# A change to a kernel

A Trainium2 kernel in raw Bass. Each change is traced through the code before it is run; then its result is given, and at the end why.

## The inputs

From the reference program:

~~~python
kernel_name = 'mk_sandwich_d1_jaxref_r4_0b5ec1'
~~~

The reference program's inputs, by name, type and shape:

~~~text
L0_attn_inputs: float32 [4, 1024, 256]
L0_attn_ln1_scale: float32 [256]
L0_attn_ln1_bias: float32 [256]
L0_attn_wq: float32 [256, 16, 16]
L0_attn_wk: float32 [256, 16, 16]
L0_attn_wv: float32 [256, 16, 16]
L0_attn_wo: float32 [16, 16, 256]
L0_attn_ln2_scale: float32 [256]
L0_attn_ln2_bias: float32 [256]
L0_attn_w1: float32 [256, 1024]
L0_attn_b1: float32 [1024]
L0_attn_w2: float32 [1024, 256]
L0_attn_b2: float32 [256]
L0_ffn_gate_w: float32 [256, 8]
L0_ffn_sh_gate: float32 [256, 512]
L0_ffn_sh_up: float32 [256, 512]
L0_ffn_sh_down: float32 [512, 256]
L0_ffn_rt_gate: float32 [8, 256, 512]
L0_ffn_rt_up: float32 [8, 256, 512]
L0_ffn_rt_down: float32 [8, 512, 256]
~~~

## The kernel

This version passes the check below. Parts that the changes do not touch are left out, as marked.

~~~python
from contextlib import ExitStack
import concourse.bass as bass
from concourse import mybir
ALU = mybir.AluOpType
ACT = mybir.ActivationFunctionType
AX = mybir.AxisListType
F32 = mybir.dt.float32
I32 = mybir.dt.int32
U32 = mybir.dt.uint32
P = 128
B, S, D = 4, 1024, 256
H, DH, MLP = 16, 16, 1024
E, I = 8, 512
KC = D // P
TOK = B * S
STEP = 256
NS = TOK // STEP
NT = TOK // P
STEPS_PER_BATCH = S // STEP
VW = 32
VU = DH + 1
G = 4
NRT = NT + E - 1
EW = 2 * KC * I + (I // P) * D
EPS_OUTER, EPS_INNER, KERNEL_EPS = 1e-5, 1e-6, 1e-3
C_ID, C_CAUSAL, C_STRICT, C_ONES = 0, P, 2 * P, 3 * P
C_BLOCK = 4 * P
C_KEEP = C_BLOCK + 8 * VU
C_EREV = C_KEEP + NS
C_TILE = C_EREV + E
C_N = C_TILE + NRT * (E - 1)
def late(k, n):
    return not isinstance(k, int) or k >= n
def hold(eng, sem, value):
    eng.wait_ge(sem, value)
    eng.nop(nofuse=True)
class Chain:
    def __init__(self, eng, sem, per, rnd):
        self.eng, self.sem, self.base, self.n = eng, sem, rnd * per, 0
    def did(self, ins):
        self.n += 1
        ins.then_inc(self.sem, 1)
    def settle(self):
        self.eng.wait_ge(self.sem, self.base + self.n)
def build(nc, x, ln1s, ln1b, wq, wk, wv, wo, ln2s, ln2b, w1, b1, w2, b2, gw, shg, shu, shd, rtg, rtu, rtd, cst,
          h_d, xn_d, xt_d, xs_d, ysh_d, yr_d, out):
    with ExitStack() as ctx:
        def sb(name, shape, dt=F32):
            return ctx.enter_context(nc.sbuf_tensor(name, shape, dt))
        def sem(name):
            return ctx.enter_context(nc.semaphore(name))
        ew = sb("ew", [P, E, EW])
        first = ew[:, E - 2:E, :].rearrange("p e n -> p (e n)")
        wqkv_s = first[:, 0:KC * 3 * D].rearrange("p (c n) -> p c n", c=KC)
        o = KC * 3 * D
        wo_s = first[:, o:o + KC * D].rearrange("p (c n) -> p c n", c=KC)
        o += KC * D
        w1_s = first[:, o:o + KC * MLP].rearrange("p (c n) -> p c n", c=KC)
        o += KC * MLP
        w2_s = first[:, o:o + (MLP // P) * D].rearrange("p (c n) -> p c n", c=MLP // P)
        shw = sb("shw", [P, EW])
        def parts(w):
            return (w[:, 0:KC * I].rearrange("p (c n) -> p c n", c=KC),
                    w[:, KC * I:2 * KC * I].rearrange("p (c n) -> p c n", c=KC),
                    w[:, 2 * KC * I:EW].rearrange("p (c n) -> p c n", c=I // P))
        shg_s, shu_s, shd_s = parts(shw)
        gw_s = sb("gw_s", [P, KC, E])
        cols = sb("cols", [P, 4 * KC + MLP // P])
        ln1s_c, ln1b_c, ln2s_c, ln2b_c = (cols[:, i * KC:(i + 1) * KC] for i in range(4))
        b1_c = cols[:, 4 * KC:]
        b2_s = sb("b2_s", [P, D])
        cs = sb("cs", [P, C_TILE])
        ident = cs[:, C_ID:C_ID + P]
# ... lines 74 to 79 left out
        eps_o = sb("eps_o", [P, 2])
        eps_i = sb("eps_i", [P, 2])
        xin = [sb(f"xin{i}", [P, 2, D]) for i in range(2)]
        xr = sb("xr", [P, 2, D])
        xn = [sb(f"xn{i}", [P, 2, D]) for i in range(2)]
# ... lines 85 to 97 left out
        att = sb("att", [P, KC, STEP])
        x2 = sb("x2", [P, 2, D])
# ... lines 100 to 102 left out
        ht = sb("ht", [P, MLP // P, STEP])
        x3 = sb("x3", [P, 2, D])
        hh = [sb(f"hh{i}", [P, 2, D]) for i in range(2)]
        zrow = hh[0][:, 0, :]
        xm = [sb(f"xm{i}", [P, 2, D]) for i in range(2)]
        x3t = [sb(f"x3t{i}", [P, KC, STEP]) for i in range(2)]
# ... lines 109 to 114 stand in the diff
        score = sb("score", [P, NT])
        cnt = [sb(f"cnt{i}", [P, E]) for i in range(4)]
        cnt_i = sb("cnt_i", [P, E], I32)
        slot = sb("slot", [P, NT], U32)
        tcmp = x2[0:1, :, :].rearrange("p a n -> p (a n)")[:, 0:NRT * (E - 1)].rearrange("p (t e) -> p t e", t=NRT)
        tnum = z2[0:1, :, :].rearrange("p a n -> p (a n)")[:, 0:NRT * (E - 1)].rearrange("p (t e) -> p t e", t=NRT)
        eid_f = sb("eid_f", [1, NRT])
        eid = sb("eid", [1, NRT], I32)
        idx = [sb(f"idx{i}", [P, 2], U32) for i in range(2)]
        bank = [ctx.enter_context(nc.psum_tensor(f"bank{i}", [P, 512], F32)) for i in range(8)]
# ... lines 125 to 135 stand in the diff
        xv = x.rearrange("b (s u p) d -> (b s) p u d", u=2, p=P)
        outv = out.rearrange("b (s u p) d -> (b s) p u d", u=2, p=P)
        hv = h_d.rearrange("(s u p) d -> s p u d", u=2, p=P)
        xnv = xn_d.rearrange("(s u p) d -> s p u d", u=2, p=P)
# ... lines 140 to 146 stand in the diff
            return v[bass.ds(k, 1)].rearrange("a p d -> p (a d)")
        ysh = [xin[0], xin[1]]
        sg = [z, x1t, qt, kk]
        actt = [ht[:, 0:4, :], ht[:, 4:8, :]]
        xs_t = [att[:, 0, :], att[:, 1, :]]
# ... lines 152 to 155 left out
        y_r = [ot[0][:, 0:2, :].rearrange("p a n -> p (a n)"), ot[1][:, 0:2, :].rearrange("p a n -> p (a n)")]
        block = ctx.enter_context(nc.Block())
        @block.sync
        def _(sp):
# ... lines 160 to 192 stand in the diff
                    if late(k, 1):
                        sp.wait_ge(s_["pe_sc"], 8 * k)
                    for g in range(2):
                        for h in range(8):
                            r = slice(h * DH, (h + 1) * DH)
                            sp.dma_start(qx[r, g, :, h, :],
                                         qt[r, g, :].rearrange("p (u n) -> p u n", u=2)).then_inc(s_["expanded"], 16)
                if ahead:
                    hold(sp, s_["lnx"], 6 * (k + 1))
                    sp.dma_start(xin[par][:, :, :], pick(xv, k + 2)).then_inc(p_["xin_ld"][par], 16)
                if b:
                    hold(sp, s_["lny"], 14 * (k - 1))
                    sp.dma_start(pick(hv, k - 2), hh[par][:, :, :]).then_inc(p_["h_s"][par], 16)
                    sp.dma_start(pick(xnv, k - 2), xm[par][:, :, :]).then_inc(p_["xm_s"][par], 16)
                if m:
                    sp.dma_start(xr[:, :, :], pick(xv, k - 1)).then_inc(s_["xr_ld"], 16)
                if b:
                    hold(sp, s_["x3t_done"], k - 1)
# ... lines 211 to 234 stand in the diff
            def row_load(s, par):
                sp.dma_start(xn[par][:, :, :], pick(xnv, s)).then_inc(p_["xsl"][par], 16)
            def sh_store(s, par):
                hold(sp, s_["sh_y"], s + 1)
# ... lines 239 to 246 stand in the diff
                    hold(sp, s_["sh_g"], 4 * (s + 1))
                    sh_load(s + 2, par)
                    hold(sp, s_["sc_sc"], 4 * (s + 1))
                    row_load(s + 2, par)
# ... lines 251 to 253 left out
            for par in range(2):
                sp.wait_ge(p_["sct"][par], 16 * NT // 2)
            def r_load(t, par):
                sp.dma_start(xs_t[par], pick3(xsv, t)).then_inc(p_["rld"][par], 16)
# ... lines 258 to 275 stand in the diff
            sp.sem_inc(s_["fin_pool"], 1)
            def f_load(s, par):
                sp.dma_start(xin[par][:, :, :], pick(yshv, s)).then_inc(p_["fld"][par], 16)
                sp.dma_start(hh[par][:, :, :], pick(hv, s)).then_inc(p_["fld"][par], 16)
            for par in range(2):
                sp.wait_ge(p_["yst"][par], 16 * (NS // 2))
                f_load(par, par)
# ... lines 283 to 293 stand in the diff
        @block.gpsimd
        def _(pool):
            nc.gpsimd.memset(zrow, 0.0).then_inc(s_["zeroed"], 1)
            nc.gpsimd.memset(half[:, :], -0.5).then_inc(s_["small_c"], 1)
            nc.gpsimd.memset(eps_o[:, :], EPS_OUTER).then_inc(s_["small_c"], 1)
# ... lines 299 to 305 left out
            def rsqrt(which, eps, stats, n, rs, rnd):
                _, mv, ve, r = lns[which]
                pool.wait_ge(s_[stats], n)
                nc.gpsimd.tensor_tensor(ve[:, :], mv[:, :, 1], eps[:, :], ALU.add).then_inc(s_[rs], 1)
                pool.wait_ge(s_[rs], 2 * rnd + 1)
                nc.gpsimd.tensor_tensor(r[:, :], ve[:, :], half[:, :], ALU.pow).then_inc(s_[rs], 1)
            def step(k, par, f, b, ahead):
                if ahead:
                    rsqrt("x", eps_o, "lnx", 6 * (k + 1) + 4, "rs_x", k + 1)
                if b:
                    rsqrt("y", eps_o, "lny", 14 * (k - 2) + 5, "rs_y", k - 2)
                if ahead:
                    rsqrt("n", eps_i, "lnn", 6 * (k + 1) + 4, "rs_n", k + 1)
                if b:
                    rsqrt("h", eps_o, "lny", 14 * (k - 2) + 12, "rs_h", k - 2)
                if f:
# ... lines 322 to 334 stand in the diff
                for par in range(2):
                    step(2 * i + par, par, True, True, True)
            for k in range(NS - 2, NS):
# ... lines 338 to 340 left out
            pool.wait_ge(s_["zeroed"], 49)
            with pool.Fori(0, NS // 2) as i:
                for par in range(2):
                    hold(pool, s_["sc_sc"], 4 * (2 * i + par + 1))
                    for u in range(2):
                        nc.gpsimd.indirect_dma_start(
                            out=xs_d, out_offset=bass.IndirectOffsetOnAxis(ap=idx[par][:, u:u + 1], axis=0),
                            in_=xm[par][:, u, :], in_offset=None).then_inc(p_["sct"][par], 16)
            def gather(i, par):
                hold(pool, p_["idx_c"][par], i + 1)
                for u in range(2):
                    nc.gpsimd.indirect_dma_start(
                        out=xn[par][:, u, :], out_offset=None, in_=yr_d,
                        in_offset=bass.IndirectOffsetOnAxis(ap=idx[par][:, u:u + 1], axis=0)).then_inc(p_["gat"][par], 16)
            pool.wait_ge(s_["fin_pool"], 1)
            gather(0, 0)
            gather(0, 1)
# ... lines 358 to 367 stand in the diff
                if f:
                    act.wait_ge(s_["pe_zt"], k + 1)
                    if late(k, 1):
                        act.wait_ge(s_["pe_v"], k)
                    for c in range(KC):
                        ins = nc.scalar.activation(x1t[:, c, :], two(R0)[:, c, :], ACT.Identity,
                                                   bias=ln1b_c[:, c:c + 1], scale=ln1s_c[:, c:c + 1])
                    ins.then_inc(s_["x1t_done"], 1)
                    act.wait_ge(s_["pe_v"], k + 1)
                    if late(k, 1):
                        act.wait_ge(s_["pe_av"], 8 * k)
                        act.wait_ge(s_["pe_u"], 2 * k)
# ... lines 380 to 385 stand in the diff
                    for c in range(KC):
                        ins = nc.scalar.activation(y2t[:, c, :], two(R1)[:, c, :], ACT.Identity,
                                                   bias=ln2b_c[:, c:c + 1], scale=ln2s_c[:, c:c + 1])
                    ins.then_inc(s_["y2t_done"], 1)
                if f:
                    act.wait_ge(s_["pe_kt"], k + 1)
                    if late(k, 1):
                        act.wait_ge(s_["pe_sc"], 8 * k)
                    nc.scalar.activation(kt[:, :, :], two(R2), ACT.Copy).then_inc(s_["kt_done"], 1)
                if m:
                    if late(k, 2):
                        act.wait_ge(s_["pe_w2"], k - 1)
                    for j in range(4):
                        act.wait_ge(s_["pe_w1"], 4 * (k - 1) + j + 1)
# ... lines 400 to 403 left out
                        ins.then_inc(s_["gelu"], 1)
                if b:
                    act.wait_ge(s_["pe_x3t"], k - 2 + 1)
                    if late(k, 4):
                        act.wait_ge(p_["xt_s"][par], 16 * (i - 1))
                        act.wait_ge(s_["pe_log"], k - 3)
                    nc.scalar.activation(x3t[par][:, :, :], two(R1), ACT.Copy).then_inc(s_["x3t_done"], 1)
                if f:
                    for u in range(2):
                        act.wait_ge(s_["pe_av"], 8 * k + 4 * (u + 1))
                        if late(k, 1):
                            act.wait_ge(s_["pe_otr"], 2 * k)
                        nc.scalar.activation(ot[u][:, :, :].rearrange("p a n -> p (a n)"), (X, Y)[u][:, :],
                                             ACT.Copy).then_inc(s_["o_done"], 1)
                    act.wait_ge(s_["pe_att"], k + 1)
# ... lines 419 to 425 stand in the diff
            with act.Fori(2, NS // 2) as i:
                for par in range(2):
                    step(2 * i + par, i, par, True, True, True)
# ... lines 429 to 431 left out
            nc.scalar.activation(score[:, :], top[:, :], ACT.Sigmoid).then_inc(s_["route_act"], 1)
            def sh_up(s):
                for j in range(4):
                    act.wait_ge(s_["sh_g"], 4 * s + j + 1)
                    if late(s, 1):
                        act.wait_ge(s_["sh_act"], 4 * s - 4 + j + 1)
                    nc.scalar.activation(sg[j][:, 0, :], two(bank[j])[:, 0, :], ACT.Silu).then_inc(s_["sh_silu"], 1)
            def sh_down(s, i, par):
                act.wait_ge(s_["sh_down"], s + 1)
                if late(i, 1):
                    act.wait_ge(p_["yst"][par], 16 * i)
                nc.scalar.activation(ysh[par][:, :, :], two(bank[4 + par]), ACT.Copy).then_inc(s_["sh_y"], 1)
# ... lines 444 to 455 left out
            def r_xt(t, par):
# ... lines 457 to 461 left out
            def r_silu(t, par):
# ... lines 463 to 466 left out
            def r_y(t, i, par):
# ... lines 468 to 486 left out
        def _(dve):
            def stats(c, which, src):
                bs, mv, _, _ = lns[which]
                for u in range(2):
                    c.did(nc.vector.bn_stats(bs[:, u, :], src[:, u, :]))
                hold(dve, c.sem, c.base + c.n)
                for u in range(2):
                    c.did(nc.vector.bn_aggr(mv[:, u, :], bs[:, u, :]))
            def normalise(c, which, dst, src):
                _, mv, _, r = lns[which]
                for u in range(2):
                    c.did(nc.vector.tensor_scalar(dst[:, u, :], src[:, u, :], mv[:, u, 0:1], r[:, u:u + 1],
                                                  ALU.subtract, ALU.mult))
# ... lines 500 to 551 left out
            def state(k, u):
# ... lines 553 to 559 left out
                for g in range(2):
                    dst = sx[1 - u][:, g, :, 0:VU]
                    if u:
                        ins = nc.vector.scalar_tensor_tensor(out=dst, in0=su[:, g, :, :],
                                                             scalar=cs[:, bass.ds(C_KEEP + k, 1)], in1=block_mask,
                                                             op0=ALU.mult, op1=ALU.mult)
                    else:
                        ins = nc.vector.tensor_tensor(dst, su[:, g, :, :], block_mask, ALU.mult)
# ... lines 568 to 575 left out
            def norm(k, u):
# ... lines 577 to 588 left out
            def mid(k, par):
# ... lines 590 to 598 left out
                if late(k, 1):
                    dve.wait_ge(s_["pe_y2t"], k)
                normalise(c, "a", z2, x2)
            def step(k, i, par, f, b, ahead):
                if f:
                    dve.wait_ge(s_["pe_q"], k + 1)
                    if late(k, 1):
                        dve.wait_ge(s_["expanded"], 256 * k)
                        dve.wait_ge(s_["pe_av"], 8 * k)
                    nc.vector.tensor_scalar(qt[:, :, :], two(R1), 0.0, KERNEL_EPS, ALU.max, ALU.add).then_inc(s_["qt_done"], 1)
                    dve.wait_ge(s_["pe_k"], k + 1)
                    if late(k, 1):
                        dve.wait_ge(s_["pe_u"], 2 * k)
                    nc.vector.tensor_scalar(kk[:, :, :], two(R2), 0.0, KERNEL_EPS, ALU.max, ALU.add).then_inc(s_["kk_done"], 1)
# ... lines 613 to 625 left out
                if f:
                    state(k, 0)
                    mask(k, 0)
# ... lines 629 to 639 stand in the diff
                    norm(k, 1)
                    mid(k, par)
# ... lines 642 to 648 stand in the diff
            with dve.Fori(2, NS // 2 - 1) as i:
                for par in range(2):
                    step(2 * i + par, i, par, True, True, True)
            for k in range(NS - 2, NS):
# ... lines 653 to 658 stand in the diff
                c.settle()
            def over_e(a):
                return a.rearrange("p (t a) -> p t a", a=1).to_broadcast([P, NT, E])
            def over_t(a):
                return a.rearrange("p (a e) -> p a e", a=1).to_broadcast([P, NT, E])
            r0, r1, r2, r3 = (r[:, :, :] for r in rt)
            dve.wait_ge(s_["logit_done"], NS)
            do(nc.vector.tensor_reduce(top[:, :], logit[:, :, :], AX.X, ALU.max))
            do(nc.vector.tensor_tensor(r1, logit[:, :, :], over_e(top[:, :]), ALU.is_equal))
            do(nc.vector.tensor_tensor(r1, r1, over_t(erev), ALU.mult))
# ... lines 669 to 674 stand in the diff
            do(nc.vector.tensor_copy(r1, total))
            src, dst = rt[1], rt[2]
            d = 1
            while d < NT:
                nc.vector.tensor_copy(dst[:, 0:d, :], src[:, 0:d, :])
                do(nc.vector.tensor_tensor(dst[:, d:, :], src[:, d:, :], src[:, 0:NT - d, :], ALU.add))
# ... lines 681 to 686 stand in the diff
            a, b_ = cnt[1], cnt[2]
            do(nc.vector.tensor_copy(a[:, :], cnt[0][:, :]))
            d = 1
            while d < E:
                nc.vector.tensor_copy(b_[:, 0:d], a[:, 0:d])
                do(nc.vector.tensor_tensor(b_[:, d:], a[:, d:], a[:, 0:E - d], ALU.add))
# ... lines 693 to 700 left out
            do(nc.vector.tensor_reduce(rm[:, :], r3, AX.X, ALU.add))
            do(nc.vector.tensor_copy(slot[:, :], rm[:, :]))
            dve.wait_ge(s_["tnum_ld"], 16)
            do(nc.vector.tensor_tensor(tcmp, tnum,
                                       a[0:1, 0:E - 1].rearrange("p (a e) -> p a e", a=1).to_broadcast([1, NRT, E - 1]),
                                       ALU.is_ge))
# ... lines 707 to 730 stand in the diff
                    scale(2 * i + par, i, par)
            def r_att(t, par):
                dve.wait_ge(s_["r_at"], t + 1)
                if late(t, 2):
                    dve.wait_ge(s_["r_dn"], t - 1)
                nc.vector.tensor_copy(att_r[par][:, :, :], bank[4][:, :].rearrange("p (c n) -> p c n", c=4)).then_inc(s_["r_att"], 1)
            def r_act(t, par):
                dve.wait_ge(s_["r_silu"], t + 1)
                if late(t, 2):
                    dve.wait_ge(s_["r_at"], t - 1)
                nc.vector.tensor_tensor(act_r[par], sgr[par], bank[2 * par + 1][:, :], ALU.mult).then_inc(s_["r_act"], 1)
# ... lines 742 to 746 left out
            with dve.Fori(2, (NRT - 1) // 2) as i:
                for par in range(2):
                    r_att(2 * i + par - 2, par)
                    r_act(2 * i + par - 1, 1 - par)
            for t in (NRT - 3, NRT - 2):
                r_att(t, t % 2)
                r_act(t + 1, 1 - t % 2)
            r_att(NRT - 1, (NRT - 1) % 2)
            def put_idx(s, i, par):
# ... lines 756 to 788 stand in the diff
            def tile(a, c, u):
                return a[:, c, u * P:(u + 1) * P]
            def score(k, j):
                u, q = divmod(j, 4)
                g = q // 2
                if late(k, 1) or j >= 2:
                    pe.wait_ge(s_["masks"], 8 * k + j - 1)
                mm((S0, S1)[j % 2][:, :], tile(kt, g, u), qx[:, g, u, 4 * (q % 2):4 * (q % 2) + 4, :].rearrange("p h n -> p (h n)"),
                   start=True, stop=True).then_inc(s_["pe_sc"], 1)
            def attend(k, j, b):
                u, q = divmod(j, 4)
                o = (X, Y)[u]
                if q == 0:
                    pe.wait_ge(s_["state"], 2 * (2 * k + u)) if late(k, 1) or u else pe.wait_ge(s_["pool_c"], 4)
                    if u == 0:
                        if b:
                            pe.wait_ge(s_["lny"], 14 * (k - 2) + 1)
                        elif late(k, 1):
                            pe.wait_ge(s_["o_done"], 2 * k - 1)
                    else:
                        if b:
                            pe.wait_ge(s_["logit_done"], k - 1)
                        elif late(k, 1):
                            pe.wait_ge(s_["o_done"], 2 * k)
                pe.wait_ge(s_["masks"], 8 * k + j + 1)
# ... lines 814 to 819 left out
                ins.then_inc(s_["pe_av"], 1)
            def update(k, u):
                if late(k, 1) or u:
                    pe.wait_ge(s_["state"], 2 * (2 * k + u) - 1)
# ... lines 824 to 826 left out
                ins.then_inc(s_["pe_u"], 1)
# ... lines 828 to 832 left out
            def otr(k, u, m):
                pe.wait_ge(s_["o_done"], 2 * k + u + 1)
                if m:
                    pe.wait_ge(s_["gelu"], 4 * (k - 1) + 3 + u)
# ... lines 837 to 842 stand in the diff
                return ins
            def step(k, par, f, m, b):
                if f:
                    pe.wait_ge(s_["lnn"], 6 * (k + 1))
                    if late(k, 1):
                        pe.wait_ge(s_["norm"], 4 * k)
                    turn(two(R0), z).then_inc(s_["pe_zt"], 1)
                    pe.wait_ge(s_["x1t_done"], k + 1)
                    if late(k, 1):
                        pe.wait_ge(s_["att_done"], k)
# ... lines 853 to 856 left out
                    ins.then_inc(s_["pe_q"], 1)
# ... lines 858 to 865 left out
                if m:
                    pe.wait_ge(s_["lna"], 7 * k)
                    pe.wait_ge(s_["qt_done"], k + 1) if f else pe.wait_ge(s_["att_done"], k)
                    turn(two(R1), z2).then_inc(s_["pe_y2t"], 1)
                if f:
                    pe.wait_ge(s_["kk_done"], k + 1)
                    turn(two(R2), kk).then_inc(s_["pe_kt"], 1)
                if m:
                    pe.wait_ge(s_["y2t_done"], k)
                    for j in range(4):
                        if j == 0 and f:
                            pe.wait_ge(s_["vx_done"], k + 1)
                        if j == 2 and f:
                            pe.wait_ge(s_["kt_done"], k + 1)
                        if j == 3:
                            pe.wait_ge(s_["gelu"], 4 * (k - 1) + 1)
# ... lines 882 to 886 left out
                        ins.then_inc(s_["pe_w1"], 1)
                if b:
                    pe.wait_ge(s_["lny"], 14 * (k - 1))
                    if m:
                        pe.wait_ge(s_["gelu"], 4 * (k - 1) + 2)
                    turn(two(R1), xm[par]).then_inc(s_["pe_x3t"], 1)
                if f:
                    pe.wait_ge(s_["vx_done"], k + 1)
                    update(k, 0)
                    pe.wait_ge(s_["expanded"], 256 * (k + 1))
                    pe.wait_ge(s_["kt_done"], k + 1)
                    score(k, 0)
                    score(k, 1)
                if b:
                    pe.wait_ge(s_["x3t_done"], k - 1)
                    if f:
# ... lines 903 to 917 stand in the diff
                    attend(k, 7, b)
                    otr(k, 0, m)
                if m:
                    if f:
                        pe.wait_ge(s_["o_done"], 2 * k + 1)
                    pe.wait_ge(s_["gelu"], 4 * k)
# ... lines 924 to 926 left out
                if m:
                    w2_part(k - 1, 1).then_inc(s_["pe_w2"], 1)
                if f:
                    pe.wait_ge(s_["norm"], 4 * k + 4)
                    if b:
# ... lines 932 to 942 stand in the diff
                for par in range(2):
                    step(2 * i + par, par, True, True, True)
            step(NS, 0, False, True, True)
            step(NS + 1, 1, False, False, True)
            def sh_gate(s, i, par):
                pe.wait_ge(p_["sld"][par], 16 * (i + 1))
                for j in range(4):
                    if late(s, 1):
                        pe.wait_ge(s_["sh_act"], 4 * s - 4 + j + 1)
                    for a, w in enumerate((shg_s, shu_s)):
                        for c in range(KC):
                            ins = mm(two(bank[j])[:, a, :], w[:, c, j * P:(j + 1) * P], x3t[par][:, c, :],
                                     start=(c == 0), stop=(c == KC - 1))
                    ins.then_inc(s_["sh_g"], 1)
            def sh_out(s, par):
                pe.wait_ge(s_["sh_act"], 4 * s + 4)
                if late(s, 2):
                    pe.wait_ge(s_["sh_y"], s - 1)
                for u in range(2):
                    for n in range(I // P):
# ... lines 963 to 975 stand in the diff
            with pe.Fori(1, NS // 2 - 1) as i:
                for par in range(2):
                    sh_gate(2 * i + par + 1, i + par, 1 - par)
                    sh_out(2 * i + par, par)
            sh_gate(NS - 1, NS // 2 - 1, 1)
# ... lines 981 to 983 left out
            pe.wait_ge(s_["ex_w"], 16 * 3 * E)
            def r_turn(t, i, par):
                pe.wait_ge(p_["rld"][par], 16 * (i + 1))
                if late(t, 2):
                    pe.wait_ge(s_["r_xt"], t - 1)
                for c in range(KC):
                    ins = nc.tensor.transpose(bank[6 + par][:, c * P:(c + 1) * P], xs_t[par][:, c * P:(c + 1) * P], ident)
                ins.then_inc(s_["r_t"], 1)
            def weights(t):
                return ew[:, bass.ds(pe.value_load(eid[0:1, bass.ds(t, 1)], min_val=0, max_val=E - 1), 1), :].rearrange("p a n -> p (a n)")
            def r_gu(t, par):
                g, up, _ = parts(weights(t))
                pe.wait_ge(s_["r_xt"], t + 1)
                if late(t, 2):
                    pe.wait_ge(s_["r_act"], t - 1)
# ... lines 999 to 1001 left out
                ins.then_inc(s_["r_gu"], 1)
            def r_at(t, par):
# ... lines 1004 to 1009 left out
            def r_dn(t, par):
# ... lines 1011 to 1077 left out
~~~

## The check

Each version is built for the chip and then run in the instruction-level simulator with its race detector on. The run must end, and the outputs must be finite and agree with the reference within bounds. A version can fail by a data race, a semaphore race, a deadlock, NaN or inf, wrong values, a read of memory that it has not written, or a refusal by the build. The simulator fills memory that was never written with NaN and refuses most reads of bytes that still belong to an earlier tile.

## Change 1, to the kernel above

~~~diff
--- before.py
+++ after.py
@@ -109,6 +109,7 @@
         lns = {n: (sb("bs_" + n, [P, 2, 6]), sb("mv_" + n, [P, 2, 2]), sb("ve_" + n, [P, 2]), sb("rs_" + n, [P, 2]))
                for n in ("x", "n", "a", "y", "h")}
         logit = sb("logit", [P, NT, E])
+        lt = att[0:E, 0, :]
         top = sb("top", [P, NT])
         rt = [x2b[i // 2][:, i % 2, :].rearrange("p (t e) -> p t e", t=NT) for i in range(4)]
         rm = sb("rm", [P, NT])
@@ -125,11 +126,11 @@
         R0, R1, R2, S0, S1, X, Y, U = bank
         def two(b):
             return b[:, :].rearrange("p (a n) -> p a n", a=2)
-        names = ("w_load ones_set zeroed front_w x1t_done qt_done kk_done vx_done kt_done expanded masks o_done "
-                 "norm att_done y2t_done gelu x3t_done logit_done state pe_zt pe_q pe_k pe_v pe_y2t pe_kt pe_w1 pe_x3t pe_log pe_u pe_sc pe_av "
+        names = ("w_load ones_set zeroed sh_w c_load front_w x1t_done qt_done kk_done vx_done kt_done expanded masks o_done "
+                 "norm att_done y2t_done gelu x3t_done logit_done lt_done pe_lt state pe_zt pe_q pe_k pe_v pe_y2t pe_kt pe_w1 pe_x3t pe_log pe_u pe_sc pe_av "
                  "pe_otr pe_att pe_wo pe_w2 lnx lnn lna lny rs_x rs_n rs_a rs_y rs_h x2b_done "
                  "h_st xm_st xt_st xr_ld pool_c small_c route tnum_ld eid_done route_pe route_act sh_g sh_silu sh_act sh_down sh_y "
-                 "r_t r_xt r_gu r_silu r_act r_at r_att r_dn r_y ex_w front_free fin fin_pool sc_x sc_sc").split()
+                 "r_t r_xt r_gu r_silu r_act r_at r_att r_dn r_y ex_w front_free fin fin_a rs_xn fin_pool sc_x sc_sc").split()
         s_ = {n: sem(n) for n in names}
         par_names = "xin_ld h_s xm_s xt_s sld yst rld rst gat fld fst xsl idx_c sct".split()
         p_ = {n: [sem(f"{n}{i}") for i in range(2)] for n in par_names}
@@ -140,7 +141,7 @@
         yshv = ysh_d.rearrange("(s u p) d -> s p u d", u=2, p=P)
         xsv = xs_d.rearrange("(t p) d -> t p d", p=P)
         yrv = yr_d.rearrange("(t p) d -> t p d", p=P)
-        W_LOADS = 17
+        C_LOADS, W_LOADS = 6, 8
         def pick(v, k):
             return v[bass.ds(k, 1)].rearrange("a p u d -> p (a u) d")
         def pick3(v, k):
@@ -160,33 +161,34 @@
             def load_x(k, par, i):
                 sp.dma_start(xin[par][:, :, :], pick(xv, k)).then_inc(p_["xin_ld"][par], 16)
             load_x(0, 0, 0)
-            sp.dma_start(cs[:, :], cst[:, 0:C_TILE]).then_inc(s_["w_load"], 16)
-            for src, dst in ((ln1s, ln1s_c), (ln1b, ln1b_c), (ln2s, ln2s_c), (ln2b, ln2b_c), (b1, b1_c)):
+            sp.dma_start(cs[:, :], cst[:, 0:C_TILE]).then_inc(s_["c_load"], 16)
+            for src, dst in ((ln1s, ln1s_c), (ln1b, ln1b_c)):
+                with nc.allow_non_contiguous_dma(reason="a vector into a column per chunk"):
+                    sp.dma_start(dst, src.rearrange("(c p) -> p c", p=P)).then_inc(s_["c_load"], 16)
+            for i, w in enumerate((wq, wk, wv)):
+                sp.dma_start(wqkv_s[:, :, i * D:(i + 1) * D],
+                             w.rearrange("(c p) h m -> p c (h m)", p=P)).then_inc(s_["c_load"], 16)
+            load_x(1, 1, 0)
+            sp.dma_start(wo_s, wo.rearrange("h m d -> (h m) d").rearrange("(c p) d -> p c d", p=P)).then_inc(s_["w_load"], 16)
+            for src, dst in ((ln2s, ln2s_c), (ln2b, ln2b_c), (b1, b1_c)):
                 with nc.allow_non_contiguous_dma(reason="a vector into a column per chunk"):
                     sp.dma_start(dst, src.rearrange("(c p) -> p c", p=P)).then_inc(s_["w_load"], 16)
             sp.dma_start(b2_s[:, :], b2.rearrange("(a d) -> a d", a=1).to_broadcast([P, D])).then_inc(s_["w_load"], 16)
-            for i, w in enumerate((wq, wk, wv)):
-                sp.dma_start(wqkv_s[:, :, i * D:(i + 1) * D],
-                             w.rearrange("(c p) h m -> p c (h m)", p=P)).then_inc(s_["w_load"], 16)
-            sp.dma_start(wo_s, wo.rearrange("h m d -> (h m) d").rearrange("(c p) d -> p c d", p=P)).then_inc(s_["w_load"], 16)
-            sp.dma_start(w1_s, w1.rearrange("(c p) n -> p c n", p=P)).then_inc(s_["w_load"], 16)
-            sp.dma_start(w2_s, w2.rearrange("(c p) n -> p c n", p=P)).then_inc(s_["w_load"], 16)
-            sp.dma_start(gw_s[:, :, :], gw.rearrange("(c p) n -> p c n", p=P)).then_inc(s_["w_load"], 16)
-            for w, dst in ((shg, shg_s), (shu, shu_s), (shd, shd_s)):
-                sp.dma_start(dst, w.rearrange("(c p) n -> p c n", p=P)).then_inc(s_["w_load"], 16)
-            load_x(1, 1, 0)
-            sp.wait_ge(s_["zeroed"], 1)
-            n = NRT // 3
-            for j in range(3):
+            def later_weights():
+                sp.dma_start(w1_s, w1.rearrange("(c p) n -> p c n", p=P)).then_inc(s_["w_load"], 16)
+                sp.dma_start(w2_s, w2.rearrange("(c p) n -> p c n", p=P)).then_inc(s_["w_load"], 16)
+                sp.dma_start(gw_s[:, :, :], gw.rearrange("(c p) n -> p c n", p=P)).then_inc(s_["w_load"], 16)
+            def zero_rows(j):
+                n = NRT // 3
                 sp.dma_start(xs_d[j * n * P:(j + 1) * n * P, :].rearrange("(t p) d -> p t d", p=P),
                              zrow.rearrange("p (a d) -> p a d", a=1).to_broadcast([P, n, D])).then_inc(s_["zeroed"], 16)
+            def shared_load():
+                for w, dst in ((shg, shg_s), (shu, shu_s), (shd, shd_s)):
+                    sp.dma_start(dst, w.rearrange("(c p) n -> p c n", p=P)).then_inc(s_["sh_w"], 16)
             def expert_load(e):
-                g, u, d = parts(ew[:, e, :])
-                sp.dma_start(g, rtg[e].rearrange("(c p) n -> p c n", p=P)).then_inc(s_["ex_w"], 16)
-                sp.dma_start(u, rtu[e].rearrange("(c p) n -> p c n", p=P)).then_inc(s_["ex_w"], 16)
-                sp.dma_start(d, rtd[e].rearrange("(c p) n -> p c n", p=P)).then_inc(s_["ex_w"], 16)
-            for e in range(E - 2):
-                expert_load(e)
+                dst = ew[:, bass.ds(e, 1), :].rearrange("p a n -> p (a n)")
+                for d, w in zip(parts(dst), (rtg, rtu, rtd)):
+                    sp.dma_start(d, w[bass.ds(e, 1)].rearrange("a (c p) n -> p (a c) n", p=P)).then_inc(s_["ex_w"], 16)
             def step(k, i, par, f, m, b, ahead):
                 if f:
                     hold(sp, s_["qt_done"], k + 1)
@@ -211,24 +213,29 @@
                     sp.dma_start(xt_d[bass.ds(k - 2, 1)].rearrange("a p n -> p (a n)"),
                                  x3t[par][:, :, :].rearrange("p a n -> p (a n)")).then_inc(p_["xt_s"][par], 16)
             sp.wait_ge(s_["pool_c"], 5)
+            sp.wait_ge(s_["zeroed"], 1)
             for k in range(4):
                 step(k, k // 2, k % 2, True, k >= 1, k >= 2, True)
+                if k == 0:
+                    later_weights()
+                if k <= 1:
+                    zero_rows(k)
+                if k == 1:
+                    zero_rows(2)
+                if k == 2:
+                    shared_load()
+                if k == 3:
+                    expert_load(E - 3)
             with sp.Fori(2, NS // 2 - 1) as i:
                 for par in range(2):
                     step(2 * i + par, i, par, True, True, True, True)
+                expert_load(i - 2)
             for k in range(NS - 2, NS):
                 step(k, k // 2, k % 2, True, True, True, False)
             step(NS, NS // 2, 0, False, True, True, False)
             step(NS + 1, NS // 2, 1, False, False, True, False)
             sp.wait_ge(s_["pe_y2t"], NS)
             sp.dma_start(tnum, cst[0:1, C_TILE:C_N].rearrange("p (t e) -> p t e", t=NRT)).then_inc(s_["tnum_ld"], 16)
-            sp.wait_ge(s_["pe_w2"], NS)
-            for e in range(E - 2, E):
-                expert_load(e)
-            for par in range(2):
-                sp.wait_ge(p_["xt_s"][par], 16 * (NS // 2))
-                sp.wait_ge(p_["xm_s"][par], 16 * (NS // 2))
-                sp.wait_ge(p_["h_s"][par], 16 * (NS // 2))
             def sh_load(s, par):
                 sp.dma_start(x3t[par][:, :, :].rearrange("p a n -> p (a n)"),
                              xt_d[bass.ds(s, 1)].rearrange("a p n -> p (a n)")).then_inc(p_["sld"][par], 16)
@@ -239,8 +246,15 @@
                 sp.dma_start(pick(yshv, s), ysh[par][:, :, :]).then_inc(p_["yst"][par], 16)
             sp.wait_ge(s_["pe_log"], NS)
             for par in range(2):
+                sp.wait_ge(p_["xt_s"][par], 16 * (NS // 2))
                 sh_load(par, par)
+            for par in range(2):
+                sp.wait_ge(p_["xm_s"][par], 16 * (NS // 2))
+                sp.wait_ge(p_["h_s"][par], 16 * (NS // 2))
                 row_load(par, par)
+            sp.wait_ge(s_["pe_w2"], NS)
+            for e in range(E - 2, E):
+                expert_load(e)
             with sp.Fori(0, NS // 2 - 1) as i:
                 for par in range(2):
                     s = 2 * i + par
@@ -258,18 +272,19 @@
             def r_store(t, par):
                 hold(sp, s_["r_y"], t + 1)
                 sp.dma_start(pick3(yrv, t), y_r[par]).then_inc(p_["rst"][par], 16)
+            def r_next(t, par):
+                hold(sp, s_["r_t"], t - 1)
+                r_load(t, par)
             r_load(0, 0)
             r_load(1, 1)
-            with sp.Fori(0, (NRT - 3) // 2) as i:
-                for par in range(2):
-                    t = 2 * i + par
-                    hold(sp, s_["r_t"], t + 1)
-                    r_load(t + 2, par)
-                    r_store(t, par)
-            t = NRT - 3
-            hold(sp, s_["r_t"], t + 1)
-            r_load(t + 2, t % 2)
-            for t in range(NRT - 3, NRT):
+            for t in (2, 3):
+                r_next(t, t % 2)
+            with sp.Fori(2, (NRT - 1) // 2) as i:
+                for par in range(2):
+                    r_next(2 * i + par, par)
+                    r_store(2 * i + par - 4, par)
+            r_next(NRT - 1, 0)
+            for t in range(NRT - 5, NRT):
                 r_store(t, t % 2)
             sp.wait_ge(p_["rst"][0], 16 * ((NRT + 1) // 2))
             sp.wait_ge(p_["rst"][1], 16 * (NRT // 2))
@@ -283,11 +298,11 @@
             with sp.Fori(0, NS // 2 - 1) as i:
                 for par in range(2):
                     s = 2 * i + par
-                    hold(sp, s_["fin"], 8 * (s + 1))
+                    hold(sp, s_["fin"], 3 * (s + 1))
                     sp.dma_start(pick(outv, s), xm[par][:, :, :]).then_inc(p_["fst"][par], 16)
                     f_load(s + 2, par)
             for s in (NS - 2, NS - 1):
-                hold(sp, s_["fin"], 8 * (s + 1))
+                hold(sp, s_["fin"], 3 * (s + 1))
                 sp.dma_start(pick(outv, s), xm[s % 2][:, :, :]).then_inc(p_["fst"][s % 2], 16)
             for par in range(2):
                 sp.wait_ge(p_["fst"][par], 16 * (NS // 2))
@@ -322,13 +337,14 @@
                     rsqrt("a", eps_i, "lna", 7 * k + 5, "rs_a", k)
                     if late(k, 2):
                         pool.wait_ge(s_["lny"], 14 * (k - 2) + 1)
+                    if not late(k, 1):
+                        pool.wait_ge(s_["w_load"], 16 * W_LOADS)
                     nc.gpsimd.tensor_tensor(x2b[par][:, :, :], x2[:, :, :],
                                             b2_s[:, :].rearrange("p (a d) -> p a d", a=1).to_broadcast([P, 2, D]),
                                             ALU.add).then_inc(s_["x2b_done"], 1)
             rsqrt("x", eps_o, "lnx", 4, "rs_x", 0)
             rsqrt("n", eps_i, "lnn", 4, "rs_n", 0)
             nc.gpsimd.memset(qx[:, :, :, :, :], 0.0).then_inc(s_["pool_c"], 1)
-            pool.wait_ge(s_["w_load"], 16 * W_LOADS)
             for k in range(4):
                 step(k, k % 2, True, k >= 2, True)
             with pool.Fori(2, NS // 2 - 1) as i:
@@ -358,10 +374,10 @@
             with pool.Fori(0, NS // 2 - 1) as i:
                 for par in range(2):
                     s = 2 * i + par
-                    rsqrt("x", eps_o, "fin", 8 * s + 5, "rs_x", NS + s)
+                    rsqrt("xn"[s % 2 if isinstance(s, int) else par], eps_o, "fin_a", 5 * s + 5, "rs_xn", s)
                     gather(i + 1, par)
             for s in (NS - 2, NS - 1):
-                rsqrt("x", eps_o, "fin", 8 * s + 5, "rs_x", NS + s)
+                rsqrt("xn"[s % 2 if isinstance(s, int) else par], eps_o, "fin_a", 5 * s + 5, "rs_xn", s)
         @block.scalar
         def _(act):
             def step(k, i, par, f, m, b):
@@ -380,6 +396,8 @@
                     nc.scalar.activation(vx[:, :, :, 0:DH], R0[:, :].rearrange("p (u h m) -> p u h m", u=2, h=H),
                                          ACT.Copy).then_inc(s_["vx_done"], 1)
                 if m:
+                    if not late(k, 2):
+                        act.wait_ge(s_["w_load"], 16 * W_LOADS)
                     act.wait_ge(s_["pe_y2t"], k)
                     if late(k, 2):
                         act.wait_ge(s_["pe_w1"], 4 * (k - 1))
@@ -419,7 +437,7 @@
                     if late(k, 1):
                         act.wait_ge(s_["pe_wo"], k)
                     nc.scalar.activation(att[:, :, :], two(R1), ACT.Copy).then_inc(s_["att_done"], 1)
-            act.wait_ge(s_["w_load"], 16 * W_LOADS)
+            act.wait_ge(s_["c_load"], 16 * C_LOADS)
             act.wait_ge(s_["pool_c"], 4)
             for k in range(4):
                 step(k, k // 2, k % 2, True, k >= 1, k >= 2)
@@ -629,11 +647,21 @@
                     mask(k, 1)
                 if b:
                     dve.wait_ge(s_["pe_log"], k - 1)
+                    if late(k, 3):
+                        dve.wait_ge(s_["pe_lt"], k - 2)
+                    dve.wait_ge(s_["pe_wo"], k if f else NS)
+                    nc.vector.tensor_copy(lt, Y[0:E, 0:STEP]).then_inc(s_["lt_done"], 1)
+                def keep_logits():
+                    dve.wait_ge(s_["pe_lt"], k - 1)
                     nc.vector.tensor_copy(logit[:, bass.ds(2 * (k - 2), 2), :],
-                                          Y[:, 0:2 * E].rearrange("p (u e) -> p u e", u=2)).then_inc(s_["logit_done"], 1)
+                                          Y[:, STEP:STEP + 2 * E].rearrange("p (u e) -> p u e", u=2)).then_inc(s_["logit_done"], 1)
+                if b and not f:
+                    keep_logits()
                 if f:
                     for j in range(2, 8):
                         mask(k, j)
+                        if j == 5 and b:
+                            keep_logits()
                         if j == 5:
                             state(k, 1)
                     norm(k, 0)
@@ -642,7 +670,7 @@
             dve.wait_ge(s_["pool_c"], 4)
             ca = in_norm(in_stats(0, 0, 0), 0, 0)
             in_z(ca, 0, 0)
-            dve.wait_ge(s_["w_load"], 16 * W_LOADS)
+            dve.wait_ge(s_["c_load"], 16 * C_LOADS)
             dve.wait_ge(s_["pool_c"], 4)
             for k in range(4):
                 step(k, k // 2, k % 2, True, k >= 2, True)
@@ -653,6 +681,21 @@
                 step(k, k // 2, k % 2, True, True, k + 1 < NS)
             step(NS, NS // 2, 0, False, True, False)
             step(NS + 1, NS // 2, 1, False, True, False)
+            def sh_act(s, par):
+                if late(s, 2):
+                    dve.wait_ge(s_["sh_down"], s - 1)
+                for j in range(4):
+                    dve.wait_ge(s_["sh_silu"], 4 * s + j + 1)
+                    nc.vector.tensor_tensor(actt[par][:, j, :], sg[j][:, 0, :], two(bank[j])[:, 1, :],
+                                            ALU.mult).then_inc(s_["sh_act"], 1)
+            def scale(s, i, par):
+                dve.wait_ge(p_["xsl"][par], 16 * (i + 1))
+                if late(i, 1):
+                    dve.wait_ge(p_["sct"][par], 32 * i)
+                for u in range(2):
+                    nc.vector.tensor_scalar(xm[par][:, u, :], xn[par][:, u, :], score[:, bass.ds(2 * s + u, 1)], None,
+                                            ALU.mult).then_inc(s_["sc_sc"], 1)
+                    nc.vector.tensor_copy(idx[par][:, u:u + 1], slot[:, bass.ds(2 * s + u, 1)]).then_inc(s_["sc_sc"], 1)
             c = Chain(dve, s_["route"], 0, 0)
             def do(ins):
                 c.did(ins)
@@ -669,6 +712,7 @@
             do(nc.vector.tensor_reduce(rm[:, :], r1, AX.X, ALU.max))
             do(nc.vector.tensor_tensor(r0, r1, over_e(rm[:, :]), ALU.is_equal))
             assert c.n == 5
+            sh_act(0, 0)
             dve.wait_ge(s_["route_pe"], 1)
             rank = bank[6][:, 0:NT * E].rearrange("p (t e) -> p t e", t=NT)
             total = bank[6][:, NT * E:2 * NT * E].rearrange("p (t e) -> p t e", t=NT)
@@ -681,6 +725,7 @@
                 src, dst = dst, src
                 d *= 2
             upto = src[:, :, :]
+            sh_act(1, 1)
             do(nc.vector.tensor_scalar(cnt_i[:, :], src[:, NT - 1, :], float(P - 1), None, ALU.add))
             do(nc.vector.tensor_scalar(cnt_i[:, :], cnt_i[:, :], 7, None, ALU.logical_shift_right))
             do(nc.vector.tensor_copy(cnt[0][:, :], cnt_i[:, :]))
@@ -707,24 +752,8 @@
             do(nc.vector.tensor_reduce(eid_f[:, :], tcmp, AX.X, ALU.add))
             nc.vector.tensor_copy(eid[:, :], eid_f[:, :]).then_inc(s_["eid_done"], 1)
             dve.wait_ge(s_["route_act"], 1)
-            def sh_act(s, par):
-                if late(s, 2):
-                    dve.wait_ge(s_["sh_down"], s - 1)
-                for j in range(4):
-                    dve.wait_ge(s_["sh_silu"], 4 * s + j + 1)
-                    nc.vector.tensor_tensor(actt[par][:, j, :], sg[j][:, 0, :], two(bank[j])[:, 1, :],
-                                            ALU.mult).then_inc(s_["sh_act"], 1)
-            def scale(s, i, par):
-                dve.wait_ge(p_["xsl"][par], 16 * (i + 1))
-                if late(i, 1):
-                    dve.wait_ge(p_["sct"][par], 32 * i)
-                for u in range(2):
-                    nc.vector.tensor_scalar(xm[par][:, u, :], xn[par][:, u, :], score[:, bass.ds(2 * s + u, 1)], None,
-                                            ALU.mult).then_inc(s_["sc_sc"], 1)
-                    nc.vector.tensor_copy(idx[par][:, u:u + 1], slot[:, bass.ds(2 * s + u, 1)]).then_inc(s_["sc_sc"], 1)
-            for s in range(2):
-                sh_act(s, s)
-                scale(s, 0, s)
+            scale(0, 0, 0)
+            scale(1, 0, 1)
             with dve.Fori(1, NS // 2) as i:
                 for par in range(2):
                     sh_act(2 * i + par, par)
@@ -756,33 +785,40 @@
                 if late(i, 1):
                     dve.wait_ge(p_["gat"][par], 32 * i)
                 nc.vector.tensor_copy(idx[par][:, :], slot[:, bass.ds(2 * s, 2)]).then_inc(p_["idx_c"][par], 1)
-            def fin(s, i, par):
-                c = Chain(dve, s_["fin"], 8, s)
-                if late(s, 1):
-                    c.settle()
+            f3 = (x3, x2)
+            def fin_sum(s, i, par):
+                c = Chain(dve, s_["fin_a"], 5, s)
                 dve.wait_ge(p_["fld"][par], 32 * (i + 1))
                 dve.wait_ge(p_["gat"][par], 32 * (i + 1))
-                c.did(nc.vector.tensor_tensor(x3[:, :, :], xin[par][:, :, :], xn[par][:, :, :], ALU.add))
+                if late(i, 1):
+                    dve.wait_ge(s_["fin"], 3 * (s - 1))
+                c.did(nc.vector.tensor_tensor(f3[par][:, :, :], xin[par][:, :, :], xn[par][:, :, :], ALU.add))
                 c.settle()
-                stats(c, "x", x3)
-                dve.wait_ge(s_["rs_x"], 2 * (NS + s) + 2)
-                normalise(c, "x", x3, x3)
+                stats(c, "xn"[par], f3[par])
+            def fin_out(s, i, par):
+                c = Chain(dve, s_["fin"], 3, s)
+                dve.wait_ge(s_["rs_xn"], 2 * s + 2)
+                normalise(c, "xn"[par], f3[par], f3[par])
                 c.settle()
                 if late(i, 1):
                     dve.wait_ge(p_["fst"][par], 16 * i)
-                c.did(nc.vector.tensor_tensor(xm[par][:, :, :], x3[:, :, :], hh[par][:, :, :], ALU.add))
+                c.did(nc.vector.tensor_tensor(xm[par][:, :, :], f3[par][:, :, :], hh[par][:, :, :], ALU.add))
             for par in range(2):
-                dve.wait_ge(p_["sct"][par], 16 * NT // 2 * 1)
+                dve.wait_ge(p_["sct"][par], 16 * NT // 2)
                 put_idx(par, 0, par)
+            fin_sum(0, 0, 0)
             for s in range(2):
-                fin(s, 0, s)
                 put_idx(s + 2, 1, s)
+                fin_sum(s + 1, (s + 1) // 2, (s + 1) % 2)
+                fin_out(s, 0, s)
             with dve.Fori(1, NS // 2 - 1) as i:
                 for par in range(2):
-                    fin(2 * i + par, i, par)
                     put_idx(2 * i + par + 2, i + 1, par)
-            for s in (NS - 2, NS - 1):
-                fin(s, NS // 2 - 1, s % 2)
+                    fin_sum(2 * i + par + 1, i + par, 1 - par)
+                    fin_out(2 * i + par, i, par)
+            fin_sum(NS - 1, NS // 2 - 1, 1)
+            fin_out(NS - 2, NS // 2 - 1, 0)
+            fin_out(NS - 1, NS // 2 - 1, 1)
         @block.tensor
         def _(pe):
             mm = nc.tensor.matmul
@@ -837,6 +873,11 @@
                 for q in range(4):
                     ins = nc.tensor.transpose((R2, R0)[u][:, q * P:(q + 1) * P], ot[u][:, q, :], ident)
                 ins.then_inc(s_["pe_otr"], 1)
+            def logits_turn(k):
+                pe.wait_ge(s_["lt_done"], k - 1)
+                for u in range(2):
+                    ins = nc.tensor.transpose(Y[:, STEP + u * E:STEP + (u + 1) * E], lt[:, u * P:(u + 1) * P], ident[0:E, 0:E])
+                ins.then_inc(s_["pe_lt"], 1)
             def w2_part(k, u):
                 for n in range(MLP // P):
                     ins = mm(two(X)[:, u, :], tile(ht, n, u), w2_s[:, n, :], start=(n == 0), stop=(n == MLP // P - 1))
@@ -903,15 +944,17 @@
                         pe.wait_ge(s_["o_done"], 2 * k)
                     else:
                         pe.wait_ge(s_["logit_done"], k - 2)
-                    for u in range(2):
-                        for c in range(KC):
-                            ins = mm(Y[:, u * E:(u + 1) * E], tile(x3t[par], c, u), gw_s[:, c, :],
-                                     start=(c == 0), stop=(c == KC - 1))
+                    for c in range(KC):
+                        ins = mm(Y[0:E, 0:STEP], gw_s[:, c, :], x3t[par][:, c, :], start=(c == 0), stop=(c == KC - 1))
                     ins.then_inc(s_["pe_log"], 1)
+                if b and not f:
+                    logits_turn(k)
                 if f:
                     attend(k, 0, b)
                     for j in range(2, 8):
                         score(k, j)
+                        if j == 5 and b:
+                            logits_turn(k)
                         if j == 3:
                             update(k, 1)
                         attend(k, j - 1, b)
@@ -932,11 +975,13 @@
                         pe.wait_ge(s_["x3t_done"], k - 1)
                     turn(two(R1), at).then_inc(s_["pe_att"], 1)
                     pe.wait_ge(s_["att_done"], k + 1)
+                    if not late(k, 1):
+                        pe.wait_ge(s_["w_load"], 16 * W_LOADS)
                     for u in range(2):
                         for c in range(KC):
                             ins = mm(two(R2)[:, u, :], tile(att, c, u), wo_s[:, c, :], start=(c == 0), stop=(c == KC - 1))
                     ins.then_inc(s_["pe_wo"], 1)
-            pe.wait_ge(s_["w_load"], 16 * W_LOADS)
+            pe.wait_ge(s_["c_load"], 16 * C_LOADS)
             for k in range(4):
                 step(k, k % 2, True, k >= 1, k >= 2)
             with pe.Fori(2, NS // 2) as i:
@@ -963,13 +1008,13 @@
                         ins = mm(two(bank[4 + par])[:, u, :], actt[par][:, n, u * P:(u + 1) * P], shd_s[:, n, :],
                                  start=(n == 0), stop=(n == I // P - 1))
                 ins.then_inc(s_["sh_down"], 1)
+            pe.wait_ge(s_["sh_w"], 48)
             sh_gate(0, 0, 0)
-            sh_gate_1 = (1, 0, 1)
+            sh_gate(1, 0, 1)
             pe.wait_ge(s_["route"], 5)
             hot = rt[0][:, :, :].rearrange("p t e -> p (t e)")
             mm(bank[6][:, 0:NT * E], strict, hot, start=True, stop=True)
             mm(bank[6][:, NT * E:2 * NT * E], ones, hot, start=True, stop=True).then_inc(s_["route_pe"], 1)
-            sh_gate(*sh_gate_1)
             sh_out(0, 0)
             sh_gate(2, 1, 0)
             sh_out(1, 1)
~~~

### Trace

1. Hunks in order.
- 109: `lt = att[0:E, 0, :]`, a view of 8 partitions by 256 fp32.
- 125: semaphores `sh_w c_load lt_done pe_lt fin_a rs_xn` added.
- 140 and 160: loads split into `c_load` (6), `w_load` (8), `sh_w` (3); zeroing and expert loads become functions.
- 211: those are issued between SP steps; experts 0 to 4 load in the loop. The tail waits are reordered.
- 258: `r_store` lags `r_next` by four.
- 283, 358, 756: the final phase becomes `fin_sum` and `fin_out` over `f3 = (x3, x2)`, with stats "x" and "n".
- 322, 380, 419, 642, 932: waits move to `c_load` or to a first-use `w_load`.
- 629, 837, 903: transposed logits in bank Y, copied to `lt`, turned back.
- 653 to 730: `sh_act(0)` and `sh_act(1)` move inside routing.
- 963: `sh_gate(1)` goes before the rank matmuls.

2. Load counts. `c_load`: cst, ln1s, ln1b, wq, wk, wv make 6, so 96. `w_load`: wo, ln2s, ln2b, b1, b2, w1, w2, gw make 8, so 128. Each is awaited only at its total. First readers: PE's `wo_s` at k=0 follows `if not late(k, 1)` with the full wait, and w1, w2 and gw come later on PE. ACT's ln2 and b1 first occur at k=1, behind `if not late(k, 2)`. Pool's b2 at k=0 is behind its wait. Closed.

3. Does the late issue of w1, w2 and gw deadlock? SP issues them after its step 0, which waits on `qt_done` 1, `lnx` 6 and `pool_c` 5. PE reaches `qt_done`'s producer with `c_load` only; Pool's `pool_c` memset precedes its w_load wait. Step 0's expansion comes before PE's wo wait. No cycle.

4. Zeroing. `zrow` is `hh[0][:, 0, :]`, and n = 39 // 3 = 13. Rows 0 go out after SP step 0, rows 1 and 2 after step 1. Could DVE overwrite `hh[0]` first? Its first write belongs to the b part, k=2. The DVE lines that write `hh` are left out, so a `zeroed` wait there cannot be quoted; the old code had the same read in flight, with pool's `wait_ge(s_["zeroed"], 49)` too late for it, so an ordering is needed there already. SP step 1 depends on nothing from step 2, so a wait for 49 at k=2 is satisfiable. Nothing printed fails.

5. Experts. `first` covers slots 6 and 7: 1536+512+2048+2048 = 6144 = 2×3072. `expert_load(E - 3)` is 5; i = 2..6 gives 0..4; slots 6 and 7 follow `pe_w2` NS, after every front matmul. Total 24 loads equals `16 * 3 * E`. The partition dim of `dst` stays dim 0; only the free offset is dynamic, so the partition rule of the Trainium skill's SBUF page holds.

6. Logits matmul: `mm(Y[0:E, 0:STEP], gw_s[:, c, :], x3t[par][:, c, :])` has K=128, M=8, N=256, which fits one bank. DVE copies it to `lt`; the transpose of [8,128] with `ident[0:E, 0:E]` gives [128,8] at columns 256+8u. All are fp32 from partition 0. Legal.

7. Order on bank Y at a middle k=5. PE logits wait `o_done` 10, so ACT has read step 4's Y. DVE's copy waits `pe_log` 4 and increments `lt_done` to 4; `logits_turn` waits 4; `keep_logits` waits `pe_lt` 4 and sets `logit_done` 4; `attend(5,4)` waits `logit_done` k-1 = 4. No two engines meet in Y. `start=True` clears only bits, and no accumulation group is open in Y then.

8. Does the trip deadlock? PE at j=5 issues score 5 (needs mask 3), then the turn, then attend 4, which waits for keep. DVE issues masks 2 to 5 and then keep. Mask 5 needs score 5, already issued. If mask 5 also needed attend 4 there would be a cycle; the `mask` body is left out. PE issues attend 3 before score 5, so double-buffered mask storage is enough.

9. `lt` shares bytes with `att`. ACT's step 4 write is read by wo; DVE waits `pe_wo` 5 before writing `lt`. ACT's next write waits `pe_att` 6, and that turn follows `logits_turn` on PE, where matmuls complete in order. At k=NS and NS+1, `pe_wo` is NS, and `pe_lt` k-2 guards the earlier read. PE's logits at NS+1 wait `logit_done` NS-1, set by keep at NS. Later `xs_t` DMA writes follow `sct`, far behind `pe_lt` NS. Closed.

10. SP tail. `sh_load` follows `pe_log` NS and its own parity's `xt_s`; `row_load` follows its parity's `xm_s`. `sh_gate` may now start before the h stores end: its banks R0, R1, R2, S0 were released through `norm`, `x3t_done`, `lna` and `gelu`, all waited by PE. `f_load` into hh still follows `h_s`. Closed.

11. Shared expert interleave. PE: `sh_gate(0)`, then `sh_gate(1)` waiting `sh_act` 1..4. DVE: five route ops, then `sh_act(0)`, before its `route_pe` wait. So PE proceeds to `route` 5 and gives `route_pe`. `sh_gate(2)` waits `sh_act` 5..8, given by `sh_act(1)` inside routing, whose silu needs `sh_g` 8, already issued. ACT's sigmoid precedes `sh_up`; its wait line is left out, but its input `top` comes from route op 1. `actt` is `ht`, last read by w2 earlier on PE. No cycle on printed lines.

12. Routed tiles. Loads: 0,1, then 2,3, then i=2..18 gives 4..37, then 38. Stores: 0..33, then 34..38. `r_next(t)` waits `r_t` t-1, so turn t-2 has read that buffer. Is the lag too long for `y_r`? When load T is held, stores through T-5 are issued. DVE runs att two and act one behind its trip, so turn T-2 should depend only on outputs older than T-4. The PE and ACT bodies that fix this are left out; the printed distances leave room.

13. Final phase. `fin_a` per sum: 1+2+2 = 5; `fin` per out: 2+1 = 3. Sums run 0; 1,2; then i=1 gives 3,4, up to i=6 giving 13,14; then 15. Outs run 0..15. `fin_sum(2)` waits `fin` 3, met by `fin_out(0)`. Pool's `rsqrt` s waits 5s+5, its second op 2s+1, and DVE waits 2s+2. Gather i+1 into `xn[par]` follows that stats wait, so the sum has read it; `idx_c` reaches 2 from `put_idx(2,1,0)`, before `fin_sum(1)`. SP loads s+2 after `fin` 3(s+1). Is `x2` free? `gat` follows `fin_pool`, which follows every expert store, and the routing use of `x2` is earlier DVE work. Closed.

14. Weighing. No fault appears in the printed lines. The riskiest new access is `lt` inside `att`; `dve.wait_ge(s_["pe_wo"], k if f else NS)` and `pe_att` after the turn cover it. Residual doubt lies in left-out lines: the `zeroed` wait before `hh`, the mask buffers, and the `y_r` pipeline. A pass is forecast.

Verdict before the run: it passes the check (chance of passing: 80 in 100).

### Result

The version passed the check.

## Why change 1 passed

A near version was refused by the build:

~~~text
AssertionError: ran out of SBUF while allocating tensor top (dt.float32[128, 32]); need 128B, have 96B (base=229248, top=229344)
  line 1119, in kernel: build(nc, *args)
  line 113, in build: top = sb("top", [P, NT])
  line 49, in sb: return ctx.enter_context(nc.sbuf_tensor(name, shape, dt))
~~~

From that version to this one:

~~~diff
--- before.py
+++ after.py
@@ -110,5 +110,5 @@
                for n in ("x", "n", "a", "y", "h")}
         logit = sb("logit", [P, NT, E])
-        lt = sb("lt", [E, STEP])
+        lt = att[0:E, 0, :]
         top = sb("top", [P, NT])
         rt = [x2b[i // 2][:, i % 2, :].rearrange("p (t e) -> p t e", t=NT) for i in range(4)]
@@ -650,5 +650,6 @@
                     if late(k, 3):
                         dve.wait_ge(s_["pe_lt"], k - 2)
-                    nc.vector.tensor_copy(lt[:, :], Y[0:E, 0:STEP]).then_inc(s_["lt_done"], 1)
+                    dve.wait_ge(s_["pe_wo"], k if f else NS)
+                    nc.vector.tensor_copy(lt, Y[0:E, 0:STEP]).then_inc(s_["lt_done"], 1)
                 def keep_logits():
                     dve.wait_ge(s_["pe_lt"], k - 1)
~~~

The build is the tight place. The near version allocated `lt = sb("lt", [E, STEP])`: 256 fp32, 1024 B, reserved on every partition although only 8 hold data. The message says `top` then needed 128 B with 96 B left. This version writes `lt = att[0:E, 0, :]`, which allocates nothing, and the build goes through. The rule comes from the message; the Bass allocator's reservation on all 128 partitions explains it.

Sharing `att` creates a hazard that the separate tensor lacked: the `wo` matmuls read `att`, and DVE now writes there. The `pe_log` k-1 wait before it already covers this, since PE issues those logits after step k-1's `wo` matmuls; the added `dve.wait_ge(s_["pe_wo"], k if f else NS)` names the same order outright. At k=5 it waits for five `pe_wo` increments, so step 4's reads are over. In the other direction, ACT refills `att` only after `pe_att` k+1, and that turn follows `logits_turn(k)` on PE. The Trainium skill's TensorE page states that matmuls start and complete in program order. `lt` itself is reused only after `pe_lt` k-2.

Dropping that wait was not run; the near run shows the space failure alone.

On a chip. No chip run of this version is shown, and a pass in the simulator leaves that open.

The trace in hindsight. The forecast was right. Step 9 decided it: it names `att` as the shared storage and closes both directions with `pe_wo` and `pe_att`. Steps 7 and 8 give the order in bank Y.

One phrase of step 1 is false: expert loads do not become a function, since `def expert_load(e):` stands in the old code too; what is new there is the `bass.ds(e, 1)` index. No later step rests on that phrase. Recounted: 6 and 8 loads, 6144 = 2×3072, expert loads 5, 0 to 4, 6 and 7, stores 0 to 33 then 34 to 38, and 5 and 3 increments per final step.

Steps 4, 8, 11 and 12 rested partly on left-out lines: the writes of `hh`, the `mask` body, the sigmoid's wait and the routed-tile bodies. The result settles these for the simulator only. The trace did not weigh the space that a separate `lt` would have cost.

To carry over. When a small scratch tile is placed inside a live tensor to save SBUF, check that its writer waits for the tensor's last reader and that the tensor's next writer follows the scratch's last read. When it is a tensor of its own instead, count its bytes on every partition.
